# A change to a kernel

A Trainium2 kernel in raw Bass. Each change is traced through the code before it is run; then its result is given, and at the end why.

## The inputs

From the reference program:

~~~python
kernel_name = 'mk_flamingo_gated_d2_seqx_r8_715ac1'
~~~

The reference program's inputs, by name, type and shape:

~~~text
x: float32 [8, 128, 256]
ctx_2048: float32 [8, 128, 256]
g_xattn: float32 [2]
g_ffn: float32 [2]
L0_xattn_Wq: float32 [256, 256]
L0_xattn_bq: float32 [256]
L0_xattn_Wk: float32 [256, 256]
L0_xattn_bk: float32 [256]
L0_xattn_Wv: float32 [256, 256]
L0_xattn_bv: float32 [256]
L0_xattn_Wo: float32 [256, 256]
L0_xattn_bo: float32 [256]
L0_ffn_router_w: float32 [256, 8]
L0_ffn_gate_w: float32 [8, 256, 512]
L0_ffn_up_w: float32 [8, 256, 512]
L0_ffn_down_w: float32 [8, 512, 256]
L1_xattn_q_w: float32 [256, 256]
L1_xattn_q_b: float32 [256]
L1_xattn_k_w: float32 [256, 256]
L1_xattn_k_b: float32 [256]
L1_xattn_v_w: float32 [256, 256]
L1_xattn_v_b: float32 [256]
L1_xattn_k_img_w: float32 [256, 256]
L1_xattn_k_img_b: float32 [256]
L1_xattn_v_img_w: float32 [256, 256]
L1_xattn_v_img_b: float32 [256]
L1_xattn_o_w: float32 [256, 256]
L1_xattn_o_b: float32 [256]
L1_xattn_norm_q_w: float32 [256]
L1_xattn_norm_k_w: float32 [256]
L1_xattn_norm_k_img_w: float32 [256]
L1_ffn_ln1_w: float32 [256]
L1_ffn_ln2_w: float32 [256]
L1_ffn_wq: float32 [256, 2048]
L1_ffn_wk: float32 [256, 2048]
L1_ffn_wv: float32 [256, 2048]
L1_ffn_wo: float32 [2048, 256]
L1_ffn_gate_w: float32 [16, 256]
L1_ffn_eg_w: float32 [16, 176, 256]
L1_ffn_eu_w: float32 [16, 176, 256]
L1_ffn_ed_w: float32 [16, 256, 176]
L1_ffn_sg_w: float32 [352, 256]
L1_ffn_su_w: float32 [352, 256]
L1_ffn_sd_w: float32 [256, 352]
~~~

## The kernel

This version passes the check below. Parts that the changes do not touch are left out, as marked.

~~~python
from contextlib import ExitStack
import concourse.bass as bass
from concourse import mybir
F32 = mybir.dt.float32
F32R = mybir.dt.float32r
BF16 = mybir.dt.bfloat16
ALU = mybir.AluOpType
ACT = mybir.ActivationFunctionType
AX = mybir.AxisListType
B, S, D = 8, 128, 256
P = 128
T = B * S
C = D // P
XH, XD = 16, 16
AH, AD = 16, 128
E0, I0 = 8, 512
E1, I1, SI = 16, 176, 352
TOPK = 6
HALF = T // 2
NEG = -3.0e38
LN_EPS, RMS_EPS = 1e-5, 1e-6
HT = P // XD
CTX = 4
SLOTS = T // P + E0 - 1
EW = 2 * C * I0 + I0 // P * D
# ... lines 26 to 31 stand in the diff
    def __init__(self, eng, sem):
        self.eng, self.sem, self.base, self.n = eng, sem, 0, 0
    def link(self, ins):
        self.n += 1
        ins.then_inc(self.sem, 1)
        self.eng.wait_ge(self.sem, self.base + self.n)
# ... lines 38 to 40 left out
def after(eng, sem, n):
    if isinstance(n, int) and n <= 0:
        return
    eng.wait_ge(sem, n)
def build(nc, ctx_d, x_d, wx_d, vec_d, col_d, gate_d, rw0_d, rw1_d, moe0_d, moe1_d, attn_d, attnv_d, out_d):
    stack = ExitStack()
    with stack:
        def sb(name, shape, dt=F32, where=None):
            return (where or stack).enter_context(nc.sbuf_tensor(name, shape, dt))
        def sem(name):
            return stack.enter_context(nc.semaphore(name))
        PS = stack.enter_context(nc.psum_tensor("PS", [P, 8, 512], F32))
# ... lines 53 to 61 left out
        rank8 = sb("rank8", [P, E0])
        rw = sb("rw", [P, C, E0 + E1])
        tile_starts = sb("tile_starts", [P, B])
        upto = sb("upto", [P, E0, E0])
        earlier = sb("earlier", [P, P])
        ones = sb("ones", [P, P])
        tile_ids = sb("tile_ids", [P, SLOTS])
# ... lines 69 to 81 left out
        def vec(name):
            return vecs[:, VEC.index(name), :]
        def col(name, c):
            return cols[:, COL.index(name), c:c + 1]
        w0 = ExitStack()
        WE = sb("WE", [P, E0, EW], where=w0)
        FX = sb("FX", [P, B, D], where=w0)
        rT = sb("rT", [P, C, T], where=w0)
        class Xb:
            def __init__(m, n, where):
# ... lines 92 to 101 left out
                if n == 0:
                    m.cT = [buf(f"cT{i}", C, S) for i in range(CTX)]
                    m.v17 = buf("v17", 3, XH, XD + 1)
                else:
                    m.sq = buf("sq", C, S)
        a = ExitStack()
# ... lines 108 to 121 stand in the diff
        route = sb("route", [P, B, E0], where=e)
        rexp = sb("rexp", [P, B, E0], where=e)
        hot = sb("hot", [P, B + 2, E0], where=e)
        sums_to = [sb(f"sums_to{n}", [P, 4 + B, E0], where=e) for n in (2, 4, 8)]
        rmax = sb("rmax", [P, B], where=e)
        rfirst = sb("rfirst", [P, B], where=e)
        place = sb("place", [P, B + 1, E0], where=e)
        more_than = sb("more_than", [P, E0, E0], where=e)
        tiles_of = sb("tiles_of", [P, E0], where=e)
        ends = sb("ends", [P, E0], where=e)
        starts = sb("starts", [P, E0], where=e)
        below = sb("below", [P, SLOTS, E0], where=e)
        posf = sb("posf", [P, B], where=e)
        pos = sb("pos", [P, B], mybir.dt.uint32, e)
        exf = sb("exf", [P, SLOTS], where=e)
# ... lines 137 to 142 stand in the diff
        tT = sb("tT", [P, C, T], where=l1)
        tTh = sb("tTh", [P, C, T], F32R, l1)
        tTl = sb("tTl", [P, C, T], F32R, l1)
        Z = sb("Z", [P, B, D], where=l1)
# ... lines 147 to 190 left out
        xs_d = nc.dram_tensor("xs_d", (SLOTS * P, D), F32).ap()
        ys_d = nc.dram_tensor("ys_d", (SLOTS * P, D), F32).ap()
# ... lines 193 to 201 left out
        class Xs:
            def __init__(s, n):
# ... lines 204 to 214 left out
                s.ctx_in = [sem(f"x{n}_ctx_in{i}") for i in range(CTX)]
        class f1:
# ... lines 217 to 233 left out
            w_in = [sem(f"f1_w_in{i}") for i in range(2)]
# ... lines 235 to 237 left out
            g_done = sem("f1_g_done")
            u_done = sem("f1_u_done")
# ... lines 240 to 249 left out
        class Es:
            n_done, n_last, lg_done, ex_done, hot_done, place_done, pos_done = (
                sem("e_" + k) for k in ("n_done", "n_last", "lg_done", "ex_done", "hot_done", "place_done", "pos_done"))
            w_in, zero_in, scattered, ctx_in = (sem("e_" + k) for k in ("w_in", "zero_in", "scattered", "ctx_in"))
            gathered = [sem(f"e_gathered{b}") for b in range(B)]
            kv_done, kv_free, kms_done, krs_done = (sem("e_" + k) for k in ("kv_done", "kv_free", "kms_done", "krs_done"))
            k1_ready, kt_done, kt_free = (sem("e_" + k) for k in ("k1_ready", "kt_done", "kt_free"))
            xs_in = [sem("e_xs_in0"), sem("e_xs_in1")]
# ... lines 258 to 263 stand in the diff
        n_done, n_last, thi_done = (sem("n_" + k) for k in ("n_done", "n_last", "thi_done"))
        aw_in = [sem("aw_in0"), sem("aw_in1")]
        av_in, av_split = sem("av_in"), sem("av_split")
        aw_split, ring_done, ring_act, ring_dve, ahi_done = (
# ... lines 268 to 270 left out
        def pool_wait(pool, sm_, n):
            after(pool, sm_, n)
            if not isinstance(n, int):
                pool.sem_inc(pool_turns, 1)
        def barrier(eng, k):
            eng.drain().then_inc(phase_end, 1)
            eng.wait_ge(phase_end, 5 * k)
        def fill(n, bank):
            for _ in range(n):
                nc.tensor.matmul(PS[:, bank, :], zeros[:, 0:P], zeros[:, :], start=True, stop=True)
# ... lines 281 to 311 left out
        def head_product(pe, h, par, which, half, si, cs=range(C)):
            w, out = which * D, PS[:, si % 4, :]
            for c in cs:
# ... lines 315 to 326 left out
        def router_product(b):
            for c in range(C):
                m = nc.tensor.matmul(PS[:, 2, b * E0:(b + 1) * E0], rT[:, c, b * S:(b + 1) * S], rw[:, c, 0:E0], start=(c == 0), stop=(c == C - 1))
            return m
        def xattn_pe(pe, L):
            s, m_ = xs[L], xbs[L]
            half_of = {"K": (0, 0), "VQ"[1 - L]: (0, D), "VQ"[L]: (1, 0), "O": (1, D)}
            def weights(name, c, a0, a1):
                half, w0 = half_of[name]
                return WX[L][:, half, c, w0 + a0:w0 + a1]
# ... lines 337 to 352 left out
            def columns(name, b, src):
                out = bank(name, b)
                for o in range(C):
                    for c in range(C):
                        m = nc.tensor.matmul(out[:, o * P:(o + 1) * P], weights(name, c, o * P, (o + 1) * P), src[:, c, :], start=(c == 0), stop=(c == C - 1))
                m.then_inc(s.turn_done, 1)
            def rows(name, b, src):
                out = bank(name, b)
                for c in range(C):
                    m = nc.tensor.matmul(out[:, 0:D], src[:, c, :], weights(name, c, 0, D), start=(c == 0), stop=(c == C - 1))
                m.then_inc(s.turn_done, 1)
            def keys(b):
                pe.wait_ge(s.ctx_in[b % CTX], 16 * (b // CTX + 1))
# ... lines 366 to 421 left out
            def routed_turn(b):
                if b < MOST:
                    pe.wait_ge(Es.n_done, b + 1)
                else:
                    pe.wait_ge(Es.n_last, b - MOST + 1)
                rows_to_columns("F", b, FX[:, b, :])
            def input_turn(b):
                if b < MOST:
                    pe.wait_ge(n_done, b + 1)
                else:
                    pe.wait_ge(n_last, b - MOST + 1)
                rows_to_columns("F", b, FX[:, b, :])
            if L == 0:
# ... lines 435 to 437 left out
                for n in steps():
# ... lines 439 to 463 left out
                    if has(n + 2) and n not in (-2, 0):
                        rows("V", n + 2, m_.cT[(n + 2) % CTX])
# ... lines 466 to 488 left out
            pe.wait_ge(Es.kv_free, 2 * B)
            pe.wait_ge(Es.kt_free, B)
            fill(4, 7)
# ... lines 492 to 532 left out
        def split_lo(lo, src, hi):
            return nc.vector.tensor_tensor(lo, src, hi.bitcast(F32), ALU.subtract)
        def xattn_act(act, L):
# ... lines 536 to 539 left out
            def copy(name, b, dst, n):
                nc.scalar.activation(dst, turn(name, b)[:, 0:n], ACT.Copy).then_inc(s.act_free, 1)
            def columns(name, b, dst):
                copy(name, b, dst[:, :, :].rearrange("p c s -> p (c s)"), D)
# ... lines 544 to 564 left out
                part = m_.prob[b % 2][:, 8 * g:8 * g + 8, :]
                nc.scalar.activation(part, part, ACT.Exp, scale=q_scale[:, b:b + 1] if L else XD ** -0.5).then_inc(s.exp_done, 1)
            def pt(b, i):
                copy(f"P{i}", b, m_.probT[:, 4 * i:4 * i + 4, :].rearrange("p t s -> p (t s)"), 4 * S)
# ... lines 569 to 579 stand in the diff
            def routed(b):
                nc.scalar.activation(rT[:, :, b * S:(b + 1) * S], turn("F", b)[:, 0:D].rearrange("p (c s) -> p c s", c=C), ACT.Copy).then_inc(s.act_free, 1)
            if L == 0:
                for n in steps():
# ... lines 584 to 587 left out
                    if has(n - 1):
                        columns("cxT", n - 1, m_.cxT)
# ... lines 590 to 609 left out
                    if n == -1:
                        columns("xT", 2, m_.xT)
# ... lines 612 to 614 left out
                    if has(n + 3) and n != -1:
                        columns("xT", n + 3, m_.xT)
                return
            for n in steps():
                if has(n + 2):
                    queries(n + 2)
                if has(n - 1):
                    columns("cxT", n - 1, m_.cxT)
# ... lines 623 to 625 left out
                if has(n + 3):
                    columns("xT", n + 3, m_.xT)
# ... lines 628 to 641 left out
        EARLY, MOST, FIRST = B // 2, B - 2, 2
        X_PARTS = [(0, FIRST), (FIRST, EARLY), (EARLY, B)]
        POWERS = [("ln1", 0, FIRST), ("ln1", FIRST, EARLY), *(("ln1", b, b + 1) for b in range(EARLY, B)), ("ln2", 0, EARLY), ("ln2", EARLY, MOST), ("ln2", MOST, MOST + 1), ("ln2", MOST + 1, B), ("ln3", 0, FIRST), ("ln3", FIRST, EARLY), ("ln3", EARLY, B),
                  ("ln4", 0, B)]
        INPUTS = [(0, 2), (2, 4), (4, MOST), (MOST, MOST + 1), (MOST + 1, B)]
        def group(norm, b):
            return [(n, b0) for n, b0, b1 in POWERS if n == norm and b0 <= b < b1][0]
        def power(pool, norm, b0=0):
            use = [(n, a) for n, a, _ in POWERS].index((norm, b0))
# ... lines 651 to 653 left out
        def powered(dve, norm, b0=0):
            dve.wait_ge(rstd_done, 1 + [(n, a) for n, a, _ in POWERS].index((norm, b0)))
# ... lines 656 to 665 left out
        def input_rows(eng, b):
            eng.wait_ge(in_power_done, 1 + [b0 <= b < b1 for b0, b1 in INPUTS].index(True))
            eng_ = nc.gpsimd if b < MOST else nc.vector
            eng_.tensor_scalar(FX[:, b, :], X[:, b, :], mv[:, b, 0:1], in_rstd[:, b:b + 1], ALU.subtract, ALU.mult).then_inc(n_done if b < MOST else n_last, 1)
        def input_high(act, b):
            act.wait_ge(xs[1].turn_done, turn_no[1]["F", b] + 1)
            for c in range(C):
                m = nc.scalar.activation(tTh[:, c, b * S:(b + 1) * S], turn_bank(1, "F", b)[:, c * P:(c + 1) * P], ACT.Copy, scale=col("ln1", c))
            m.then_inc(thi_done, 1)
        def input_low(dve, b):
            dve.wait_ge(thi_done, b + 1)
            for c in range(C):
                m = nc.vector.scalar_tensor_tensor(out=tTl[:, c, b * S:(b + 1) * S], in0=turn_bank(1, "F", b)[:, c * P:(c + 1) * P], scalar=col("ln1", c),
                                                   in1=tTh[:, c, b * S:(b + 1) * S].bitcast(F32), op0=ALU.mult, op1=ALU.subtract)
# ... lines 680 to 685 left out
        def ln_scale(out, src, b, eng=None):
            return (eng or nc.vector).tensor_scalar(out, src, mv[:, b, 0:1], rstd[:, b:b + 1], ALU.subtract, ALU.mult)
        def xattn_dve(dve, L, ch, rest_of_rows=None):
# ... lines 689 to 695 left out
            def softmax(b, g):
# ... lines 697 to 700 left out
                nc.vector.tensor_tensor(m_.prob[b % 2][:, 8 * g:8 * g + 8, :], sc, m8.unsqueeze(2).broadcast_to([P, 8, S]), ALU.subtract).then_inc(s.sub_done, 1)
# ... lines 702 to 789 left out
        def xattn_pool(pool, L):
# ... lines 791 to 800 left out
            def masked_keys(b):
                if b >= 2:
                    pool.wait_ge(s.scores_done, 2 * (b - 2) + 2)
                pool.wait_ge(Es.kt_free, KEYS.index(b) + 1)
# ... lines 805 to 849 left out
        def xattn_sp(sp):
            s = xs[0]
            def load(b):
                if b >= CTX:
                    sp.wait_ge(s.turn_done, turn_no[0]["V", b - CTX] + 1)
                sp.dma_start(xb0.cT[b % CTX][:, :, :], ctx_d[b]).then_inc(s.ctx_in[b % CTX], 16)
            def expert_weights(e):
                sp.dma_start(WE[:, e, :], moe0_d[e]).then_inc(Es.w_in, 16)
            def weights(i, half):
                sp.dma_start(WX[i][:, half, :, :], wx_d[i, half]).then_inc(wx_in[i][half], 16)
# ... lines 860 to 874 left out
            sp.dma_start(rw[:, :, 0:E0], rw0_d).then_inc(late_in, 16)
            sp.dma_start(rw[:, :, E0:E0 + E1], rw1_d).then_inc(late_in, 16)
# ... lines 877 to 884 left out
            sp.dma_start(xs_d.rearrange("(j p) n -> p j n", p=P), zeros[:, 0:D].bitcast(F32).unsqueeze(1).broadcast_to([P, SLOTS, D])).then_inc(Es.zero_in, 16)
        def column_bank(b):
            return PS[:, 4 + b % 4, 0:D].rearrange("p (c s) -> p c s", c=C)
        def loop_tiles(eng, body, j0=0, last=0):
# ... lines 889 to 908 left out
        def moe_pe(pe):
# ... lines 910 to 935 left out
            def product(u, half, par, mat, opening=False):
# ... lines 937 to 944 left out
                m.then_inc((s.g_done, s.u_done)[mat], 1)
# ... lines 946 to 975 left out
            def tile(j, par, cnt):
                pe.wait_ge(s.w_split, 4 * j + 2)
                for half in range(2):
                    u = 2 * j + half
                    for mat in range(2):
                        if not (is_first(j) and half == 0):
                            product(u, half, par, mat)
                        if is_first(j) and half and mat == 0:
                            logits_back()
                    if half and is_last_tile(j):
                        sums_in_rows(0)
                        down_in_rows(u - 1, 0, par, 4 * j + 4)
                    elif half:
                        down(u - 1, 0, par, 4 * j + 4)
                    elif not is_first(j):
                        down(u - 1, 1, 1 - par, 4 * j)
                if isinstance(j, int) and j == SJ - 2:
                    pe.wait_ge(s.cw_done, 1)
                    for b in range(B):
                        m = nc.tensor.transpose(PS[0:E1, 2 + b // 4, b % 4 * S:(b % 4 + 1) * S], cw[:, b, :], ident[:, :])
                    m.then_inc(s.ct_done, 1)
# ... lines 997 to 999 left out
        def moe_act(act):
# ... lines 1001 to 1007 left out
            for half in range(2):
                for c in range(C):
                    act.wait_ge(s.t_done, C * half + c + 1)
                    nc.scalar.activation(tTh[:, c, half * HALF:(half + 1) * HALF], tT[:, c, half * HALF:(half + 1) * HALF], ACT.Copy).then_inc(s.thi, 1)
            def tile(j, par, cnt):
                for half in range(2):
                    if is_first(j) and half:
                        act.wait_ge(s.lg_out, 1)
                        nc.scalar.activation(pr[:, :, :], lg[:, :, :], ACT.Exp).then_inc(s.ex_done, 1)
                    u = 2 * j + half
                    act.wait_ge(s.g_done, u + 1)
                    after(act, s.a_done, u - 1)
                    nc.scalar.activation(act_s[half][:, :], PS[:, 0, :], ACT.Silu).then_inc(s.silu_done, 1)
                    if is_first(j) and half == 0:
                        act.wait_ge(s.lgt_done, 1)
                        nc.scalar.activation(lgT[:, :], PS[:, 3, 0:2 * S], ACT.Copy).then_inc(s.lgt_ready, 1)
                    if is_last_tile(j):
                        act.wait_ge(s.d_done, u - 1)
                        for c in range(C):
                            nc.scalar.activation(yT[:, c, half * HALF:(half + 1) * HALF], acc(half, c), ACT.Copy).then_inc(s.y_out, 1)
                    act.wait_ge(s.h_done, u + 1)
                    after(act, s.d_done, u - 1)
                    nc.scalar.activation(hhh[half][:, :], hh[half][:, :], ACT.Copy).then_inc(s.hi_done, 1)
                if isinstance(j, int) and j == SJ - 2:
                    act.wait_ge(s.ct_done, 1)
                    for half in range(2):
                        nc.scalar.activation(cwT[:, half * HALF:(half + 1) * HALF], PS[0:E1, 2 + half, :], ACT.Copy).then_inc(s.cwt_ready, 1)
            loop_tiles(act, tile, 0, 1)
        def moe_dve(dve, ch):
# ... lines 1037 to 1039 left out
            def unit(u, half, shared, loads=None):
                dve.wait_ge(s.u_done, u + 1)
# ... lines 1042 to 1053 left out
                split_lo(hhl[half][:, :], hh[half][:, :], hhh[half][:, :]).then_inc(s.lo_done, 1)
            def logits():
# ... lines 1056 to 1059 left out
                v.tensor_tensor(lg[:, :, :].rearrange("p (g k) e -> p g k e", k=2), scores, most.unsqueeze(3).broadcast_to([P, 4, 2, E1]), ALU.subtract).then_inc(s.lg_out, 1)
# ... lines 1061 to 1076 left out
            def weights():
                ch.link(v.tensor_reduce(red[:, :], wk[:, :, :], AX.X, ALU.add))
                ch.link(v.reciprocal(red[:, :], red[:, :]))
                v.tensor_tensor(cw[:, :, :], wk[:, :, :], wide(red[:, :]), ALU.mult).then_inc(s.cw_done, 1)
            for half in range(2):
                dve.wait_ge(wo_done, AH + half)
                for k, c in enumerate((1, 0)):
                    after(dve, s.sq_done, (2 * half + 1) * k)
# ... lines 1085 to 1089 left out
            for half in range(2):
# ... lines 1091 to 1094 left out
                for c in range(C):
                    dve.wait_ge(s.thi, C * half + c + 1)
                    split_lo(tTl[:, c, cols_], tT[:, c, cols_], tTh[:, c, cols_]).then_inc(s.tlo, 1)
            for u, steps_ in enumerate(((logits,), (probabilities, largest), (chosen, weights), (), (), ())):
# ... lines 1099 to 1104 left out
        def moe_pool(pool):
            s = f1
            def split(j, par, a0, a1, k):
                nc.gpsimd.tensor_copy(wh[par][:, a0:a1], wraw[par][:, a0:a1]).then_inc(s.w_split, 1)
                pool_wait(pool, s.w_split, 4 * j + k + 1)
                nc.gpsimd.tensor_tensor(wl[par][:, a0:a1], wraw[par][:, a0:a1], wh[par][:, a0:a1].bitcast(F32), ALU.subtract).then_inc(s.w_split, 1)
            def tile(j, par, cnt):
                pool_wait(pool, s.w_in[par], 16 * cnt + 16)
                early = isinstance(j, int) and j < 2
                if not early:
                    pool_wait(pool, s.u_done, 2 * j - 2)
                split(j, par, 0, 2 * D, 0)
                if not early:
                    pool_wait(pool, s.d_done, 2 * j - 2)
                split(j, par, 2 * D, 3 * D, 2)
# ... lines 1120 to 1125 left out
        def moe_sp(sp):
            s = f1
            def weights(j):
                after(sp, s.w_split, 4 * j - 4)
                sp.dma_start(wraw[j % 2][:, :], moe1_d[j]).then_inc(s.w_in[j % 2], 16)
            def token_weights(r):
                j, (e0, left) = r + SJ, divmod(r * P, I1)
                cut = min(I1 - left, P)
                after(sp, s.h_done, 2 * j - 2 if r > 1 else 0)
# ... lines 1135 to 1139 left out
            for j in range(SJ + 2):
                weights(j)
# ... lines 1142 to 1144 left out
            for r in range(J1 - SJ):
                token_weights(r)
                if r + SJ + 2 < J1:
                    weights(r + SJ + 2)
        def slots(eng, body):
            for j in range(3):
                body(j, j % 2, (j - 3) // 2 if j % 2 else (j - 4) // 2)
            pairs = (SLOTS - 5) // 2
            with eng.Fori(0, pairs) as i:
                body(2 * i + 3, 1, i)
                body(2 * i + 4, 0, i)
            for j in (SLOTS - 2, SLOTS - 1):
                body(j, j % 2, pairs)
        def is_last(j):
            return isinstance(j, int) and j == SLOTS - 1
        def is_first(j):
            return isinstance(j, int) and j == 0
        def is_second(j):
            return isinstance(j, int) and j == 1
        def tile_rows(d, j):
            return d.rearrange("(j p) n -> j p n", p=P)[bass.ds(j, 1), :, :].rearrange("a p n -> (a p) n")
        def ffn_pe(pe):
# ... lines 1167 to 1189 stand in the diff
            pe.wait_ge(s.perm_done, 1)
            for c in range(C):
                for b in range(B):
                    m = nc.tensor.matmul(PS[:, 5, c * P:(c + 1) * P], FX[:, b, c * P:(c + 1) * P], perm[:, b, :], start=(b == 0), stop=(b == B - 1))
            m.then_inc(s.xt_done, 1)
            keys_values(3)
            def columns(par, loads):
                pe.wait_ge(s.xs_in[par], 16 * loads)
# ... lines 1198 to 1207 stand in the diff
                for k in range(I0 // P):
                    m = nc.tensor.transpose(PS[:, 4, k * P:(k + 1) * P], hs[:, k * P:(k + 1) * P], ident[:, :])
                m.then_inc(s.ht_done, 1)
            def down(j, par):
                e = pe.value_load(ex[0:1, bass.ds(j, 1)], min_val=0, max_val=E0 - 1)
                pe.wait_ge(s.ht_ready, j + 1)
                w = WE[:, bass.ds(e, 1), 2 * C * I0:EW].rearrange("p a (k n) -> p (a k) n", n=D)
                for k in range(I0 // P):
# ... lines 1216 to 1239 stand in the diff
            pe.wait_ge(s.w_in, 16 * E0)
# ... lines 1241 to 1257 stand in the diff
                nc.scalar.activation(K1[:, KEYS[i], :], PS[:, i % 4, 0:D], ACT.Copy).then_inc(Es.kt_free, 1)
        def ffn_act(act):
            s = Es
            act.wait_ge(s.lg_done, 1)
            nc.scalar.activation(rexp[:, :, :].rearrange("p b e -> p (b e)"), PS[:, 2, 0:B * E0], ACT.Exp, scale=-1.0).then_inc(s.ex_done, 1)
            def columns(j, par):
                act.wait_ge(s.xt_done, j + 1)
                nc.scalar.activation(xsT[par][:, :, :].rearrange("p c s -> p (c s)"), PS[:, 5, 0:D], ACT.Copy).then_inc(s.xt_ready, 1)
            def hidden_columns(j):
# ... lines 1267 to 1286 stand in the diff
                b = KEYS[i]
                m = nc.vector.scalar_tensor_tensor(out=K1[:, b, :], in0=K1[:, b, :], scalar=krs8[:, i:i + 1], in1=vec("nk1"), op0=ALU.mult, op1=ALU.mult)
            m.then_inc(Es.k1_ready, 1)
# ... lines 1290 to 1295 left out
        def ffn_dve(dve, ch):
# ... lines 1297 to 1310 left out
            ch.link(v.tensor_tensor(rexp[:, :, :], route[:, :, :], rmax[:, :].unsqueeze(2).broadcast_to([P, B, E0]), ALU.is_equal))
            ch.link(v.tensor_tensor(rexp[:, :, :], rexp[:, :, :], rank8[:, :].unsqueeze(1).broadcast_to([P, B, E0]), ALU.mult))
            ch.link(v.tensor_reduce(rfirst[:, :], rexp[:, :, :], AX.X, ALU.max))
            tokens_hot = hot[:, 1:B + 1, :]
            v.tensor_tensor(tokens_hot, rexp[:, :, :], rfirst[:, :].unsqueeze(2).broadcast_to([P, B, E0]), ALU.is_equal).then_inc(s.hot_done, 1)
# ... lines 1316 to 1321 left out
            v.tensor_copy(place[:, :, :].rearrange("p b e -> p (b e)"), PS[:, 3, 0:(B + 1) * E0]).then_inc(s.place_read, 1)
            dve.wait_ge(s.place_read, 1)
            ch.link(v.tensor_tensor(more_than[:, :, :], place[:, B, :].unsqueeze(2).broadcast_to([P, E0, B]),
                                    tile_starts[:, :].unsqueeze(1).broadcast_to([P, E0, B]), ALU.is_gt))
            ch.link(v.tensor_reduce(tiles_of[:, :], more_than[:, :, :], AX.X, ALU.add))
            ch.link(v.tensor_tensor(more_than[:, :, :], upto[:, :, :], tiles_of[:, :].unsqueeze(1).broadcast_to([P, E0, E0]), ALU.mult))
            ch.link(v.tensor_reduce(starts[:, :], more_than[:, :, :], AX.X, ALU.add))
            ch.link(v.tensor_tensor(place[:, 0:B, :], place[:, 0:B, :], starts[:, :].unsqueeze(1).broadcast_to([P, B, E0]), ALU.add))
# ... lines 1330 to 1335 left out
            ch.link(v.tensor_tensor(below[:, :, :], ends[:, :].unsqueeze(1).broadcast_to([P, SLOTS, E0]),
                                    tile_ids[:, :].unsqueeze(2).broadcast_to([P, SLOTS, E0]), ALU.is_le))
            ch.link(v.tensor_reduce(exf[:, :], below[:, :, :], AX.X, ALU.add))
            ch.link(v.tensor_scalar(exf[:, :], exf[:, :], float(E0 - 1), None, ALU.min))
            v.tensor_copy(ex[:, :], exf[:, :]).then_inc(s.experts_done, 1)
            def keys_values(i0, i1, done=True):
                for i in range(i0, i1):
                    b = KEYS[i]
                    dve.wait_ge(s.kv_done, i + 1)
                    v.tensor_tensor(K1[:, b, :], kv_bank(i)[:, 0:D], vec("bk1"), ALU.add).then_inc(s.kv_free, 1)
                    v.tensor_tensor(V1[:, b, :, 0:XD], kv_bank(i)[:, D:2 * D].rearrange("p (h d) -> p h d", d=XD),
                                    vec("bv1").rearrange("p (h d) -> p h d", d=XD), ALU.add).then_inc(s.kv_free, 1)
                    dve.wait_ge(s.kv_free, 2 * i + 1)
                    m = mean_square(K1[:, b, :], kjunk[:, :], kms8[:, i:i + 1])
                    if i < i1 - 1 or not done:
                        ch.link(m)
                if done:
                    m.then_inc(s.kms_done, 1)
            def output_rows(j, par, stores):
# ... lines 1355 to 1375 stand in the diff
            pool.wait_ge(s.n_last, B - MOST)
            pool.wait_ge(s.zero_in, 16)
# ... lines 1378 to 1393 stand in the diff
                    power(pool, "ln3", FIRST)
        def ffn_sp(sp):
            s = Es
            def load(j, par):
                sp.dma_start(xs_s[par][:, :], tile_rows(xs_d, j)).then_inc(s.xs_in[par], 16)
            def store(j, par):
                sp.wait_ge(s.y_ready, j + 1)
                sp.dma_start(tile_rows(ys_d, j), y_s[par][:, :]).then_inc(s.y_out[par], 16)
            def tile(j, par, i):
                if not is_first(j) and not (isinstance(j, int) and j + 2 >= SLOTS):
                    sp.wait_ge(s.xt_done, j + 1)
                    load(j + 2, par)
                if not is_first(j):
                    store(j - 1, 1 - par)
            sp.wait_ge(s.lg_done, 1)
            rest = B - CTX
# ... lines 1410 to 1415 stand in the diff
            store(SLOTS - 1, (SLOTS - 1) % 2)
        PRE_RING, PER_RING, PRE_RA, PRE_RD, PER_R = 8, 12, 6, 2, 6
        LOOPS = (AH - 4) // 4
        def attn_pe(pe):
# ... lines 1420 to 1423 left out
            def pairs(lhs, rhs, half, si):
                for t in range(4):
                    a0 = half * HALF + t * S
                    m = nc.tensor.matmul(PS[:, si % 4, t * S:(t + 1) * S], lhs[:, a0:a0 + S], rhs[:, a0:a0 + S], start=True, stop=True)
# ... lines 1428 to 1517 left out
        def attn_act(act):
            def copy(dst, half, r, si, done):
                act.wait_ge(ring_done, r + 1)
                nc.scalar.activation(dst[:, half * HALF:(half + 1) * HALF], PS[:, si % 4, :], ACT.Copy).then_inc(done, 1)
# ... lines 1522 to 1527 left out
            def values(k, place, r, si):
                act.wait_ge(ring_done, r + 1)
                nc.scalar.activation(v4[:, place:place + 2, 2 * k * S:(2 * k + 2) * S].rearrange("p s (t d) -> p s t d", d=AD),
                                     PS[:, si % 4, :].rearrange("p (t s d) -> p s t d", s=2, d=AD), ACT.Copy).then_inc(ring_act, 1)
# ... lines 1532 to 1562 left out
        def attn_dve(dve, ch):
# ... lines 1564 to 1567 left out
            def low_part(h, half, si):
                dve.wait_ge(ahi_done, 2 * h + half + 1)
                cols = slice(half * HALF, (half + 1) * HALF)
                split_lo(oTl[:, cols], PS[:, si % 4, :], oTh[:, cols]).then_inc(ring_dve, 1)
# ... lines 1572 to 1612 left out
        def attn_pool(pool):
            def split(h, par, dst, src, n, k):
                nc.gpsimd.tensor_copy(ah[par][:, dst:dst + n], araw[par][:, src:src + n]).then_inc(aw_split, 1)
                pool_wait(pool, aw_split, 4 * h + k + 1)
                nc.gpsimd.tensor_tensor(al[par][:, dst:dst + n], araw[par][:, src:src + n], ah[par][:, dst:dst + n].bitcast(F32), ALU.subtract).then_inc(aw_split, 1)
            def value_weights(m):
                pool_wait(pool, av_in, 16 * m + 16)
                if isinstance(m, int) and m == 1:
                    pool_wait(pool, ring_done, PRE_RING)
                elif not (isinstance(m, int) and m == 0):
                    pool_wait(pool, ring_done, PRE_RING + (2 * m - 3) * PER_RING + 10)
                nc.gpsimd.tensor_copy(avh[:, :, :], avraw[:, :, :]).then_inc(av_split, 1)
                pool_wait(pool, av_split, 2 * m + 1)
                nc.gpsimd.tensor_tensor(avl[:, :, :], avraw[:, :, :], avh[:, :, :].bitcast(F32), ALU.subtract).then_inc(av_split, 1)
            def head(h, par, cnt, first=False, pair=None):
                pool_wait(pool, aw_in[par], 16 * cnt + 16)
                if not first:
                    pool_wait(pool, ring_done, PRE_RING + (h - 2) * PER_RING - 4)
# ... lines 1631 to 1633 left out
                if not first:
                    pool_wait(pool, wo_done, h - 1)
# ... lines 1636 to 1657 left out
        def attn_sp(sp):
            def load(par, src):
                sp.dma_start(araw[par][:, :], src).then_inc(aw_in[par], 16)
            def load_values(m):
                after(sp, av_split, 2 * m)
                sp.dma_start(avraw[:, :, :].rearrange("p c n -> p (c n)"), attnv_d[bass.ds(m, 1), :, :].rearrange("a p n -> (a p) n")).then_inc(av_in, 16)
            def load_heads(i):
                for par in range(2):
                    sp.wait_ge(aw_split, 4 * (2 * i + par) - 4)
                    load(par, attn_d[bass.ds(2 * i + par, 1), :, :].rearrange("a p n -> (a p) n"))
            sp.wait_ge(Es.d_done, SLOTS)
# ... lines 1669 to 1688 left out
        def _(pool):
# ... lines 1690 to 1694 left out
            gp.affine_select(out=earlier[:, :], in_=earlier[:, :], compare_op=ALU.is_ge, fill=0.0, base=-1,
                             pattern=[[1, P]], channel_multiplier=-1).then_inc(pool_chain, 1)
            gp.affine_select(out=ident[:, :], in_=ident[:, :], compare_op=ALU.not_equal, fill=1.0, base=0,
                             pattern=[[-1, P]], channel_multiplier=1).then_inc(const_done, 1)
            gp.affine_select(out=head_rows[:, :], in_=head_rows[:, :], compare_op=ALU.is_ge, fill=0.0, base=0,
                             pattern=[[-XD, HT]], channel_multiplier=1).then_inc(const_done, 1)
            pool.wait_ge(const_done, 2)
            gp.affine_select(out=head_rows[:, :], in_=head_rows[:, :], compare_op=ALU.is_ge, fill=0.0, base=XD - 1,
                             pattern=[[XD, HT]], channel_multiplier=-1).then_inc(const_done, 1)
            xattn_pool(pool, 0)
            power(pool, "ln2", MOST)
            power(pool, "ln2", MOST + 1)
# ... lines 1707 to 1732 left out
        def _(dve):
# ... lines 1734 to 1764 left out
            xattn_dve(dve, 0, ch, row_stats_of)
            barrier(dve, 1)
            ffn_dve(dve, ch)
            for b in range(B - 1):
# ... lines 1769 to 1775 stand in the diff
                    for k in range(FIRST):
                        ln_scale(xb1.xn[k][:, :], X[:, k, :], k).then_inc(xs[1].ln_done, 1)
            def last_rows():
                add_experts(dve, ch, B - 1)
# ... lines 1780 to 1787 left out
def kernel(**inputs):
# ... lines 1789 to 1792 left out
    def columns(m):
        return m.reshape(C, P, -1).transpose(1, 0, 2)
    def cross(k, v, q, o):
        return np.stack([columns(np.concatenate([m.T for m in two], axis=1)) for two in ((k, v), (q, o))])
    def expert_tiles(gate, up, down, J):
        pad = ((0, J * P - gate.shape[0]), (0, 0))
        g, u, d = (np.pad(m, pad) for m in (gate, up, down))
        cols = [m.reshape(J, P, C, P).transpose(0, 3, 2, 1).reshape(J, P, D) for m in (g, u)]
        return np.concatenate(cols + [d.reshape(J, P, D)], axis=2)
    def by_partition(w):
        return w.reshape(E0, -1, P, w.shape[2]).transpose(0, 2, 1, 3).reshape(E0, P, -1)
    heads = [a["L1_ffn_" + k].reshape(C, P, AH, AD).transpose(2, 1, 0, 3).reshape(AH, P, D) for k in ("wq", "wk")]
    arrays = {
# ... lines 1806 to 1814 left out
        "rw0": columns(a["L0_ffn_router_w"]),
        "rw1": columns(a["L1_ffn_gate_w"].T),
# ... lines 1817 to 1830 left out
~~~

## The check

Each version is built for the chip and then run in the instruction-level simulator with its race detector on. The run must end, and the outputs must be finite and agree with the reference within bounds. A version can fail by a data race, a semaphore race, a deadlock, NaN or inf, wrong values, a read of memory that it has not written, or a refusal by the build. The simulator fills memory that was never written with NaN and refuses most reads of bytes that still belong to an earlier tile. The race detector takes semaphore waits and drains, with what follows from them, as order. Queue order serves between TensorE's matmuls and transposes, except in the row-tile case below; on another engine it does not order a compute instruction's write after an earlier compute instruction's read, whatever the distance. It also counts as data races, when nothing orders them, two engines on one PSUM bank and 32-partition quadrant, reads included; two matmuls from different row tiles of one tiling mode into one bank and quadrant; and two Pool instructions in which different Q7 cores both read or both write the same 16 partitions, the cores being counted from each operand's start partition. A wait on an engine's compute instruction covers its earlier compute instructions. Most reads of SBUF or PSUM bytes last written under another tensor's name are refused, padding included.

## Change 1, to the kernel above

~~~diff
--- before.py
+++ after.py
@@ -26,6 +26,7 @@
 SJ = -(-SI // P)
 J1 = SJ + E1 * I1 // P
 KEYS = [*range(B - CTX, B), *range(B - CTX)]
+KVN = 5
 VEC = ["bv0", "bo0", "bk1", "bv1", "bo1", "nk1"]
 COL = ["bk0", "bq0", "bq1", "nq1", "ln1", "ln2"]
 class Chain:
@@ -108,14 +109,10 @@
         xb0 = Xb(0, a)
         a.close()
         e = ExitStack()
-        xs_s = [sb(f"xs_s{i}", [P, D], where=e) for i in range(2)]
-        xsT = [sb(f"xsT{i}", [P, C, P], where=e) for i in range(2)]
+        xsT = [sb(f"xsT{i}", [P, C, P], F32R, e) for i in range(2)]
         gs2 = sb("gs", [P, 2, I0], where=e)
         gs = [gs2[:, i, :] for i in range(2)]
         perm = gs2[:, :, :].rearrange("p a n -> p (a n)").rearrange("p (b s) -> p b s", b=B)
-        hs = sb("hs", [P, I0], where=e)
-        hT = sb("hT", [P, I0 // P, P], where=e)
-        y_s = [sb(f"y_s{i}", [P, D], where=e) for i in range(2)]
         kms8 = sb("kms8", [P, B], where=e)
         krs8 = sb("krs8", [P, B], where=e)
         kjunk = sb("kjunk", [P, D], where=e)
@@ -137,6 +134,13 @@
         ex = sb("ex", [P, SLOTS], mybir.dt.int32, e)
         K1 = sb("K1", [P, B, D], where=e)
         V1 = sb("V1", [P, B, XH, XD + 1], where=e)
+        xsTl = [sb(f"xsTl{i}", [P, C, P], F32R, e) for i in range(2)]
+        wgh = [sb(f"wgh{i}", [P, C, I0], F32R, e) for i in range(2)]
+        xs_s = [sb(f"xs_s{i}", [P, D], where=e) for i in range(2)]
+        hs = sb("hs", [P, I0], where=e)
+        hT = sb("hT", [P, I0 // P, P], where=e)
+        y_s = [sb(f"y_s{i}", [P, D], where=e) for i in range(2)]
+        wgl = [sb(f"wgl{i}", [P, C, I0], F32R, e) for i in range(2)]
         e.close()
         w0.close()
         l1 = ExitStack()
@@ -258,6 +262,8 @@
             y_out = [sem("e_y_out0"), sem("e_y_out1")]
             xt_done, xt_ready, g_done, u_done, silu_done = (sem("e_" + k) for k in ("xt_done", "xt_ready", "g_done", "u_done", "silu_done"))
             place_read, ids_done, perm_done, h_ready, ht_done, ht_ready, d_done, y_ready = (sem("e_" + k) for k in ("place_read", "ids_done", "perm_done", "h_ready", "ht_done", "ht_ready", "d_done", "y_ready"))
+            xt_low, w_high = sem("e_xt_low"), sem("e_w_high")
+            w_low = [sem(f"e_w_low{i}") for i in range(2)]
             sums_done, experts_done, zeroed = sem("e_sums_done"), sem("e_experts_done"), sem("e_zeroed")
         z_done = sem("z_done")
         in_stats, in_power_done = sem("in_stats"), sem("in_power_done")
@@ -569,11 +575,13 @@
             act.wait_ge(bias_done, 1 + L)
             if L:
                 for b in range(2):
+                    if KEYS.index(b) >= KVN:
+                        key_columns(act, KEYS.index(b), KEYS.index(b) + 1)
                     act.wait_ge(Es.kt_free, KEYS.index(b) + 1)
                     for odd in range(2):
                         m = nc.scalar.activation(m_.k2T[b][:, :, odd, :], K1[:, b, :].rearrange("p (c s) -> p c s", c=C), ACT.Copy, scale=pair_rows[:, odd:odd + 1])
                     m.then_inc(s.keys_done, 1)
-                key_columns(act, MOST, B)
+                key_columns(act, KVN + 1, B)
                 nc.scalar.activation(warm[:, 0:1], mhalf[:, 0:1], ACT.Exp)
             def value_rows_back(n):
                 copy("oT", n, m_.oT[:, :, :].rearrange("p k s -> p (k s)"), 4 * S)
@@ -1167,23 +1175,24 @@
             s = Es
             pe.wait_ge(xs[0].act_free, reads_no[0]["F", B - 1])
             router_product(B - 1).then_inc(s.lg_done, 1)
-            def keys_values(i):
+            def keys_values(i, cs=range(C)):
                 b = KEYS[i]
-                after(pe, s.kv_free, 2 * i - 4 if i < MOST else 0)
-                for c in range(C):
+                after(pe, s.kv_free, 2 * i - 4 if i < KVN else 0)
+                for c in cs:
                     src = xb0.cT[b % CTX][:, c, :] if i < CTX else rT[:, c, b * S:(b + 1) * S]
                     m = nc.tensor.matmul(kv_bank(i), src, WX[1][:, 0, c, :], start=(c == 0), stop=(c == C - 1))
-                m.then_inc(s.kv_done, 1)
+                if c == C - 1:
+                    m.then_inc(s.kv_done, 1)
             nc.tensor.matmul(PS[:, 6, 0:P], ones[:, :], earlier[:, :], start=True, stop=True).then_inc(s.ids_done, 1)
             pe.wait_ge(wx_in[1][0], 16)
             pe.wait_ge(wx_in[1][1], 16)
-            keys_values(0)
-            fill(2, 0)
+            keys_values(0, (0,))
             pe.wait_ge(s.hot_done, 1)
             pl = PS[:, 3, 0:(B + 1) * E0].rearrange("p (b e) -> p b e", e=E0)
             nc.tensor.matmul(pl, earlier[:, :], hot[:, 1:, :], start=True, stop=False)
             pe.wait_ge(s.sums_done, 1)
             nc.tensor.matmul(pl, ones[:, :], sums_to[2][:, 3:, :], start=False, stop=True).then_inc(s.place_done, 1)
+            keys_values(0, (1,))
             keys_values(1)
             pe.wait_ge(s.place_read, 1)
             keys_values(2)
@@ -1198,10 +1207,17 @@
                 for c in range(C):
                     m = nc.tensor.transpose(PS[:, 5, c * P:(c + 1) * P], xs_s[par][:, c * P:(c + 1) * P], ident[:, :])
                 m.then_inc(s.xt_done, 1)
-            def up(e, par, mat, done):
-                w = WE[:, bass.ds(e, 1), mat * C * I0:(mat + 1) * C * I0].rearrange("p a (c n) -> p (a c) n", c=C)
+            def up(j, par, mat, done):
+                out = PS[:, 2 * mat + par, :]
                 for c in range(C):
-                    m = nc.tensor.matmul(PS[:, 2 * mat + par, :], xsT[par][:, c, :], w[:, c, :], start=(c == 0), stop=(c == C - 1))
+                    pe.wait_ge(s.w_high, 4 * j + 2 * mat + c + 1)
+                    nc.tensor.matmul(out, xsT[par][:, c, :], wgh[mat][:, c, :], start=(c == 0), stop=False)
+                    if mat == 0 and c == 0:
+                        pe.wait_ge(s.xt_low, j + 1)
+                    nc.tensor.matmul(out, xsTl[par][:, c, :], wgh[mat][:, c, :], start=False, stop=False)
+                for c in range(C):
+                    pe.wait_ge(s.w_low[(mat + c) % 2], 2 * j + mat + 1)
+                    m = nc.tensor.matmul(out, xsT[par][:, c, :], wgl[mat][:, c, :], start=False, stop=(c == C - 1))
                 m.then_inc(done, 1)
             def turn_hidden(j):
                 pe.wait_ge(s.h_ready, j + 1)
@@ -1216,24 +1232,23 @@
                     m = nc.tensor.matmul(PS[:, 6 + par, 0:D], hT[:, k, :], w[:, k, :], start=(k == 0), stop=(k == I0 // P - 1))
                 m.then_inc(s.d_done, 1)
             def tile(j, par, i):
-                e = pe.value_load(ex[0:1, bass.ds(j, 1)], min_val=0, max_val=E0 - 1)
                 pe.wait_ge(s.xt_ready, j + 1)
-                up(e, par, 0, s.g_done)
+                up(j, par, 0, s.g_done)
                 if is_first(j):
-                    up(e, par, 1, s.u_done)
+                    up(j, par, 1, s.u_done)
                     pe.wait_ge(s.ctx_in, 16 * C)
-                    keys_values(4)
+                    keys_values(4, (0,))
                     turn_hidden(0)
-                    keys_values(5)
+                    keys_values(4, (1,))
                     down(0, 0)
-                    pe.wait_ge(s.kv_free, 2 * MOST)
+                    pe.wait_ge(s.kv_free, 2 * KVN)
                     columns(1, 1)
                     return
                 if not is_second(j):
                     turn_hidden(j - 1)
                 if not is_last(j):
                     columns(1 - par, i + 3 - par)
-                up(e, par, 1, s.u_done)
+                up(j, par, 1, s.u_done)
                 if not is_second(j):
                     down(j - 1, 1 - par)
             pe.wait_ge(s.experts_done, 1)
@@ -1241,17 +1256,24 @@
             slots(pe, tile)
             turn_hidden(SLOTS - 1)
             down(SLOTS - 1, (SLOTS - 1) % 2)
-            for i in range(MOST, B):
+            for i in range(KVN, B):
+                if i == B - 1:
+                    pe.wait_ge(s.y_ready, SLOTS - 1)
                 keys_values(i)
             for i in range(B):
-                if i == MOST:
+                if i == KVN:
                     pe.wait_ge(s.kt_free, 3)
                     fill(15, 2)
-                pe.wait_ge(s.k1_ready, 1 if i < MOST else 2)
+                pe.wait_ge(s.k1_ready, 1 if i < KVN else 2)
                 after(pe, s.kt_free, i - 3)
                 for c in range(C):
                     m = nc.tensor.transpose(PS[:, i % 4, c * P:(c + 1) * P], K1[:, KEYS[i], c * P:(c + 1) * P], ident[:, :])
                 m.then_inc(s.kt_done, 1)
+        def expert_columns(e, mat, c):
+            a0 = (mat * C + c) * I0
+            return WE[:, bass.ds(e, 1), a0:a0 + I0].rearrange("p a n -> p (a n)")
+        def low_weights(eng, e, mat, c, done):
+            eng.tensor_tensor(wgl[mat][:, c, :], expert_columns(e, mat, c), wgh[mat][:, c, :].bitcast(F32), ALU.subtract).then_inc(done, 1)
         def key_columns(act, i0, i1):
             for i in range(i0, i1):
                 act.wait_ge(Es.kt_done, i + 1)
@@ -1267,20 +1289,39 @@
                 act.wait_ge(s.ht_done, j + 1)
                 nc.scalar.activation(hT[:, :, :].rearrange("p k s -> p (k s)"), PS[:, 4, :], ACT.Copy).then_inc(s.ht_ready, 1)
             def tile(j, par, i):
+                e = None if is_last(j) else expert(j + 1)
                 act.wait_ge(s.g_done, j + 1)
                 nc.scalar.activation(gs[par][:, :], PS[:, par, :], ACT.Silu).then_inc(s.silu_done, 1)
                 if is_first(j):
+                    weights(e, 0)
+                    act.wait_ge(s.u_done, 1)
+                    weights(e, 1)
                     hidden_columns(0)
-                elif not is_second(j):
+                    columns(1, 1)
+                    return
+                if not is_second(j):
                     hidden_columns(j - 1)
                 if not is_last(j):
                     columns(j + 1, 1 - par)
+                    weights(e, 0)
+                    act.wait_ge(s.u_done, j + 1)
+                    weights(e, 1)
+            def expert(j):
+                return act.value_load(ex[0:1, bass.ds(j, 1)], min_val=0, max_val=E0 - 1)
+            def weights(e, mat):
+                for c in range(C):
+                    nc.scalar.activation(wgh[mat][:, c, :], expert_columns(e, mat, c), ACT.Copy).then_inc(s.w_high, 1)
+            act.wait_ge(s.experts_done, 1)
+            act.wait_ge(s.w_in, 16 * E0)
+            e = expert(0)
+            weights(e, 0)
+            weights(e, 1)
             columns(0, 0)
             slots(act, tile)
             hidden_columns(SLOTS - 1)
-            key_columns(act, 0, MOST)
+            key_columns(act, 0, KVN)
         def kv_bank(i):
-            return PS[:, (1, 7, 3)[i % 3] if i < MOST else 4 + i - MOST, :]
+            return PS[:, (1, 7, 3)[i % 3] if i < KVN else (4, 5, 7)[i - KVN], :]
         def normalise_keys(dve, i0, i1, group):
             dve.wait_ge(Es.krs_done, group)
             for i in range(i0, i1):
@@ -1355,21 +1396,50 @@
                 dve.wait_ge(s.d_done, j + 1)
                 after(dve, s.y_out[par], 16 * stores)
                 v.tensor_copy(y_s[par][:, :], PS[:, 6 + par, 0:D]).then_inc(s.y_ready, 1)
+            def low_columns(j, par):
+                dve.wait_ge(s.xt_ready, j + 1)
+                split_lo(xsTl[par][:, :, :].rearrange("p c s -> p (c s)"), PS[:, 5, 0:D], xsT[par][:, :, :].rearrange("p c s -> p (c s)")).then_inc(s.xt_low, 1)
+            def expert(j):
+                return dve.value_load(ex[0:1, bass.ds(j, 1)], min_val=0, max_val=E0 - 1)
+            def low_gates(j, e):
+                for c in range(C if is_first(j) else 1):
+                    dve.wait_ge(s.w_high, 4 * j + c + 1)
+                    low_weights(v, e, 0, c, s.w_low[c])
+            def low_ups(j, e):
+                for c in range(0 if is_first(j) else 1, C):
+                    dve.wait_ge(s.w_high, 4 * j + c + 3)
+                    low_weights(v, e, 1, c, s.w_low[1 - c])
             def tile(j, par, i):
+                e = None if is_last(j) else expert(j + 1)
+                if not is_first(j) and not is_last(j):
+                    low_columns(j + 1, 1 - par)
                 dve.wait_ge(s.u_done, j + 1)
                 dve.wait_ge(s.silu_done, j + 1)
                 v.tensor_tensor(hs[:, :], gs[par][:, :], PS[:, 2 + par, :], ALU.mult).then_inc(s.h_ready, 1)
+                if not is_last(j):
+                    low_gates(j + 1, e)
                 if is_first(j):
-                    keys_values(4, MOST)
+                    keys_values(4, KVN)
                     output_rows(0, 0, 0)
-                    normalise_keys(dve, 0, MOST, 1)
-                elif not is_second(j):
+                    low_columns(1, 1)
+                    low_ups(1, e)
+                    normalise_keys(dve, 0, KVN, 1)
+                    return
+                if not is_second(j):
                     output_rows(j - 1, 1 - par, i + 1)
-            keys_values(0, 4, False)
+                if not is_last(j):
+                    low_ups(j + 1, e)
+            dve.wait_ge(s.experts_done, 1)
+            e = expert(0)
+            low_gates(0, e)
+            keys_values(0, 1, False)
+            low_columns(0, 0)
+            low_ups(0, e)
+            keys_values(1, 4, False)
             slots(dve, tile)
             output_rows(SLOTS - 1, (SLOTS - 1) % 2, (SLOTS - 1) // 2)
             dve.wait_ge(s.kms_done, 1)
-            keys_values(MOST, B)
+            keys_values(KVN, B)
         def ffn_pool(pool):
             s = Es
             pool.wait_ge(s.n_done, MOST)
@@ -1378,16 +1448,29 @@
             pool.wait_ge(s.pos_done, 1)
             for b in range(B):
                 nc.gpsimd.indirect_dma_start(xs_d, bass.IndirectOffsetOnAxis(pos[:, b:b + 1], 0), FX[:, b, :], None).then_inc(s.scattered, 16)
+            def low_parts(j):
+                e = pool.value_load(ex[0:1, bass.ds(j, 1)], min_val=0, max_val=E0 - 1)
+                pool_wait(pool, s.w_high, 4 * j + 2)
+                low_weights(nc.gpsimd, e, 0, 1, s.w_low[1])
+                pool_wait(pool, s.w_high, 4 * j + 3)
+                low_weights(nc.gpsimd, e, 1, 0, s.w_low[1])
+            def tile(j, par, i):
+                if not is_last(j):
+                    low_parts(j + 1)
+                if is_first(j):
+                    keys_power(0, KVN, 1)
             def keys_power(b0, b1, group):
                 pool.wait_ge(s.kms_done, group)
                 nc.gpsimd.tensor_tensor(krs8[:, b0:b1], kms8[:, b0:b1], mhalf[:, b0:b1], ALU.pow).then_inc(s.krs_done, 1)
-            keys_power(0, MOST, 1)
+            pool.wait_ge(s.experts_done, 1)
+            pool.wait_ge(s.u_done, 1)
+            slots(pool, tile)
             for par in range(2):
                 pool.wait_ge(s.y_out[par], 16 * ((SLOTS + 1 - par) // 2))
             for b in range(B):
                 nc.gpsimd.indirect_dma_start(FX[:, b, :], None, ys_d, bass.IndirectOffsetOnAxis(pos[:, b:b + 1], 0)).then_inc(s.gathered[b], 16)
                 if b == FIRST:
-                    keys_power(MOST, B, 2)
+                    keys_power(KVN, B, 2)
                 if b == FIRST + 1:
                     power(pool, "ln3")
                 if b == FIRST + 3:
@@ -1410,6 +1493,7 @@
             for c in range(C):
                 sp.dma_start(rT[:, c, 0:rest * S].rearrange("p (b s) -> p b s", b=rest), ctx_d[0:rest, :, c, :].rearrange("b p s -> p b s")).then_inc(s.ctx_in, 16)
             sp.wait_ge(s.scattered, 16 * B)
+            sp.wait_ge(s.kv_done, CTX)
             load(1, 1)
             load(2, 0)
             slots(sp, tile)
@@ -1769,7 +1853,7 @@
                 add_experts(dve, ch, b)
                 if b == FIRST - 1:
                     moments(ch, 0, FIRST)
-                    normalise_keys(dve, MOST, B, 2)
+                    normalise_keys(dve, KVN, B, 2)
                 if b == EARLY - 1:
                     moments(ch, FIRST, EARLY)
                     powered(dve, "ln3")
~~~

### Trace

1. Hunks in order.
- `KVN = 5` is added.
- Scope `e`: `xsT` becomes F32R. `xs_s`, `hs`, `hT` and `y_s` move behind `V1`. `xsTl`, `wgh` and `wgl` are new.
- Semaphores `xt_low`, `w_high` and `w_low[0..1]` are new.
- `xattn_act`: key copies are split at `KVN`.
- `ffn_pe`: `keys_values` takes `cs`, and `fill(2, 0)` goes. `up` becomes six F32R matmuls into bank `2*mat+par`. The key tail uses banks 4, 5 and 7.
- `ffn_act` makes `wgh`. `ffn_dve` makes `xsTl` and part of `wgl`. `ffn_pool` makes the rest of `wgl`.
- `ffn_sp` waits for `kv_done` 4. The late normalisation starts at `KVN`.

2. Layout of `e`, in bytes per partition. `xsT` 2048 and `gs` 4096 give 6144. The small tiles through `ex` bring it to about 10.6 K. `K1` 8192 and `V1` 8704 give about 27.5 K. `xsTl` gives 29.5 K, and `wgh` 8192 gives 37.7 K. The four moved groups end at 45.9 K, and `wgl` ends at 54.1 K. `e` reuses the scope of `xb0`, whose `cT[0..3]` (4096 bytes) is still read by `keys_values(0..3)`. Would early writes hit `cT`? `wgh`, `wgl` and `xsTl` are written before `kv_done` 4. `xs_s` is guarded by `sp.wait_ge(s.kv_done, CTX)`. `hs`, `hT` and `y_s` are written after `u_done` 1, which follows `keys_values(3)` on PE. The offset of `cT` depends on lines 92 to 101, which are left out. The order of allocation leaves an 8 KiB guarded window, but the printed lines cannot place `cT` in it. The full SBUF total cannot be formed either.

3. `w_high` counts. ACT gives 4 before the slots, then 2 after `g_done` j+1 and 2 after `u_done` j+1. PE waits `4 * j + 2 * mat + c + 1`: for tile 0, 1 to 4; for tile 1, 5 to 8; for tile 14, 57 to 60. Tile 14's increments come from ACT tile 13, and `is_last` stops tile 14 from adding more. The total is 60, as needed.

4. `w_low` counts. In tile 0, DVE `low_gates` raises `w_low[0]` and `w_low[1]` to 1. `low_ups` with c=0 raises `w_low[1]` to 2, and with c=1 raises `w_low[0]` to 2. PE asks `w_low[(mat+c)%2] >= 2*j+mat+1`, so 1, 1, 2, 2. In tile 1, DVE gate c=0 gives `w_low[0]`=3 and up c=1 gives 4. Pool gives `w_low[1]`=3 and 4 in the order mat 0 then mat 1. Can DVE and Pool increments of `w_low[1]` mix? Pool first waits for `u_done` 1, which needed both DVE increments, so they cannot.

5. Reuse of `wgh` and `wgl`. ACT rewrites `wgh[0]` after `g_done` j+1. That product waited for every `w_low` of mat 0, so the DVE and Pool reads are finished as well as PE's. `wgh[1]` follows the same path through `u_done`. `wgl[0][:,1]` by Pool waits `w_high` 4(j+1)+2, hence `g_done` j+1. `wgl[1][:,0]` waits 4(j+1)+3, hence `u_done` j+1. DVE writes its two parts after waiting for `u_done` j+1 itself. No engine overwrites a live operand.

6. Bank 5 has two readers now. ACT copies it and raises `xt_ready`; DVE waits for that before `split_lo`, so the two reads do not collide. PE's next `columns` comes after `up(j, par, 0, ...)`, which has waited `xt_low` j+1. In tile 0, `columns(1, 1)` also comes after it. `xsT[1-par]` is rewritten after `xt_done` j+2, issued after both products of tile j-1, whose DVE reader had also signalled. `xsTl` follows through `xt_ready`.

7. Start-up cycle? DVE takes `low_gates(0)` (ACT `w_high` 1, 2), then key 0, then `low_columns(0,0)`. This needs `xt_done` 1. On PE, keys 0, 1 and 2 need no `kv_free` (2i-4 ≤ 0), and the permutation product follows. `keys_values(3)` needs `kv_free` 2, already supplied by key 0. The perm lines are left out, but PE waits on `perm_done` as before. SP's wait for `kv_done` 4 depends on none of its later loads, because tile 0 comes from `FX`.

8. Tile 0. PE makes both products, then key 4 in halves. Bank 7 waits for `kv_free` 4, so key 1 is read. The interposed hidden transposes use bank 4, so the open group in bank 7 keeps its bits. DVE does `hs`, gate c=0 for tile 1 (`w_high` 5), key 4, output 0, `low_columns(1,1)`, `low_ups` (`w_high` 8), then normalisation. ACT reaches weights 1, `hidden_columns(0)` and `columns(1,1)` in that order. PE's `kv_free` 10 comes from five keys. Pool does tile 1 parts, then `keys_power` on `kms_done` 1. The split accumulation into bank 1 for key 0 is likewise separated from `pl` in bank 3.

9. A middle tile, j=3. PE: gate product, hidden 2, columns 4, up product, down 2. ACT: SiLU, hidden 2, columns 4, weights 4. DVE first waits for `xt_ready` 5, which needs hidden 2 (from DVE tile 2) and ACT, but not DVE tile 3. It then waits for `u_done` 4, whose low parts were issued in tile 2. Its `output_rows(2)` meets `down(2)`, which needs no later DVE result. At j=14 no new columns or weights are asked for. This closes without a cycle.

10. Key tail. Keys 5, 6 and 7 go to banks 4, 5 and 7. Bank 4 was released by `ht_ready` 15 and bank 5 by `xt_low` 15. Bank 7 held y of tile 13, closed by `pe.wait_ge(s.y_ready, SLOTS - 1)`. The `fill(15, 2)` waits for `kt_free` 3, so key 2's bank-2 copy is done. `kms_done` goes to 1 and 2, and Pool uses ranges 0:5 and 5:8 to match.

11. ACT in layer 1. `KEYS.index(0)`=4 was already copied, and index 1 is 5, so `key_columns(5, 6)` waits for `kt_done` 6. That needs `k1_ready` 2 from DVE after rows 0 and 1 are added, and Pool's group 2 at b=2. The printed chain does not need ACT's `keys_done`. The rest is `key_columns(6, 8)`, for a total of 8.

12. Operands. F32R tiles are written by ACT, DVE and Pool as F32R outputs and bitcast when subtracted. Pool touches SBUF only. DVE has one PSUM tensor input. Each engine loads its own `e` after `experts_done`, and `WE` after `w_in` directly or through `w_high`. Column offset `(mat*C+c)*I0` matches the old view. High×high, low×high and high×low leave only a tiny term out. `start` appears once per bank, at c=0.

13. Weighing. No printed line gives a fault. The residual risk is the hidden placement of `cT` against `wgh` and `wgl`, and the unseen space total. The riskiest visible access is the second read of bank 5 by DVE, closed by `pe.wait_ge(s.xt_low, j + 1)`. The forecast is that the version should pass.

Verdict before the run: it passes the check (chance of passing: 83 in 100).

### Result

The version passed the check. It also gave the right result on a Trainium2 chip.

## Why change 1 passed

A near version failed with a semaphore race:

~~~text
SemaphoreRace: Pool (I-504) increments semaphore 233:e_w_low1 from 2 to 3 and is not ordered after PE (I-3147)'s wait for it >= 2, which can be met by DVE (I-6180) (incremented it to 2) and also by this update: on hardware the wait may pass after either.
~~~

From that version to this one:

~~~diff
--- before.py
+++ after.py
@@ -1464,4 +1464,5 @@
                 nc.gpsimd.tensor_tensor(krs8[:, b0:b1], kms8[:, b0:b1], mhalf[:, b0:b1], ALU.pow).then_inc(s.krs_done, 1)
             pool.wait_ge(s.experts_done, 1)
+            pool.wait_ge(s.u_done, 1)
             slots(pool, tile)
             for par in range(2):
~~~

Tile 0 is the fragile place. There DVE raises `s.w_low[1]` to 1 and 2. From tile 1 on, Pool raises the same semaphore through `low_parts`. In tile 0, PE's up product waits `s.w_low[(mat + c) % 2]` with mat 1 and c 0, that is `w_low[1] >= 2`.

Pool's first part of tile 1 waits only `s.w_high` 6. ACT supplies that after `g_done` 1, and PE signals `g_done` 1 before it reaches that wait. `pool.wait_ge(s.u_done, 1)` closes the gap: `u_done` 1 is raised by a product that stands after the wait, so Pool's 2 to 3 is ordered behind it.

The near version lacks exactly this line. Its message names the pair: Pool's increment of `e_w_low1` from 2 to 3 against PE's wait for 2, which DVE's increment can also meet. The rule, that a wait met by one increment must not also be met, in its place, by another unordered with it, comes from the message.

From tile 1 on, the matching wait for `2 * j + 2` is reached by Pool's own increment, and the next one is Pool's too, so one wait before `slots(pool, tile)` is enough.

The trace in hindsight. Step 4 decided it: it named the DVE and Pool increments of `w_low[1]` and closed them with `u_done` 1, the line whose removal fails. It spoke of increments mixing and did not name PE's wait for 2 as the victim. Steps 2 and 13 left the place of `cT` and the space total to left-out lines. The pass settles that the build fits and that no early write spoils `cT`; step 7 also rested partly on the unseen perm lines.

To carry over. When a split of work hands one semaphore's increments from one engine to another, check that the new engine's first increment is ordered after every wait that the old engine's last increment was meant to meet, or after that last increment itself.
